# Layer norm, routed LoRA projection and multi-head latent attention over sequences

A Trainium2 kernel in raw Bass, and a series of changes to it. Each change is traced through the code, then its result is given.

The kernel loops over four sequences, and each engine runs its own instruction stream ordered by hand-placed semaphores. For each sequence, `attend` walks 80 attention slots (16 head pairs, five slots per pair) as a first body of 20 slots, a register loop and a last body with a tail. In a slot the tensor engine makes scores, the vector engine masks, negates and reduces them into `neg_max`, the scalar engine applies `Exp` and sums rows, the vector engine inverts the sums, and the pool scales `prob`. Later slots transpose `prob`, multiply it with `ckv` in `pv` and project the result. Per-slot values such as `neg_max`, `row_sum` and `inv_sum` live in rings of four entries inside the tensor `small`.

## The inputs

The reference program's inputs, by name, type and shape:

~~~text
L0_attn_hidden_states: float32 [4, 512, 512]
L0_attn_w_q_down: float32 [512, 192]
L0_attn_w_q_up_nope: float32 [192, 4096]
L0_attn_w_q_up_rope: float32 [192, 2048]
L0_attn_w_kv_down: float32 [512, 64]
L0_attn_w_k_rope: float32 [512, 64]
L0_attn_w_uk: float32 [4096, 64]
L0_attn_w_uv: float32 [4096, 64]
L0_attn_w_out: float32 [4096, 512]
L0_ffn_W_base: float32 [512, 512]
L0_ffn_b_base: float32 [512]
L0_ffn_lora_A: float32 [16, 8, 512]
L0_ffn_lora_B: float32 [16, 512, 8]
L0_ffn_router_W: float32 [16, 512]
L0_ffn_router_b: float32 [16]
L0_ffn_domain_prior: float32 [16]
L0_ffn_active: int32 [4]
~~~

## The kernel

This version passes the check below. Parts that the changes do not touch are left out, as marked.

~~~python
from contextlib import ExitStack
import numpy as np
import concourse.bass as bass
from concourse import mybir
F32 = mybir.dt.float32
F32R = mybir.dt.float32r
BF16 = mybir.dt.bfloat16
I32 = mybir.dt.int32
ALU = mybir.AluOpType
ACT = mybir.ActivationFunctionType
AX = mybir.AxisListType.X
P = 128
NB, S, D = 4, 512, 512
ST = S // P
KC = D // P
H = 32
QL, KVL, DN, DR, DV = 192, 64, 128, 64, 128
HD = KVL + DR
HALF = DR // 2
NE, R = 4, 8
NZ = NE * R
EPS_LN = 1e-5
EPS_PRIOR = 1e-12
LORA_SCALE = 16.0 / 8.0
SCORE_SCALE = float(np.float32(1.0) / np.sqrt(np.float32(DN + DR)))
MASKED = -1e30
HIGHEST = 3e38
PAIRS = H // 2
STEPS = 3 * ST
FIRST, DOWN = ST, 2 * ST
OH = D // 2
W0 = OH + NZ + NE
WB = W0 + OH
DC = QL + KVL + DR
UNITS = 5
BODY_PAIRS = 4
BODY = UNITS * BODY_PAIRS
BODIES = PAIRS // BODY_PAIRS
MEMBERS = (
# ... lines 40 to 45 left out
RING = 4
T_LAG = 3
PV_SLOT = {1: 0, 3: 1, 4: 2}
PV_GROUP = (0, 0, 1, 1, 2)
OUT_SLOT = {1: 0, 2: 1, 3: 2, 4: 3}
TAIL = UNITS + 1
ACT_BANKS = (0, 2, 4)
ACT_COPIES = (1, 1, 2, 2, 3)
DVE_COPIES = (0, 1, 1, 2, 2)
_INS = ["L0_attn_hidden_states", "L0_attn_w_q_down", "L0_attn_w_q_up_nope", "L0_attn_w_q_up_rope",
# ... lines 56 to 67 left out
    return np.ascontiguousarray(cos), np.ascontiguousarray(np.stack([sin, -sin], axis=2))
def build(nc, hidden, w_q_down, w_q_up_nope, w_q_up_rope, w_kv_down, w_k_rope, w_uk, w_uv, w_out,
          W_base, b_base, lora_A, lora_B, router_W, router_b, domain_prior, active,
          rope_cos, rope_sin, out):
    with ExitStack() as ctx:
        def sem(name):
            return ctx.enter_context(nc.semaphore(name))
        sbuf_start = (nc.sbuf_base + 31) // 32 * 32
        sbuf_end = nc.sbuf_usable_end
        cursor = [sbuf_start]
        def place(name, shape, dt, at=None):
            size = int(np.prod(shape[1:])) * mybir.dt.size(dt)
            size = (size + 31) // 32 * 32
            where = cursor if at is None else at
            t = nc.alloc_sbuf_tensor_at(name, list(shape), dt, offset=where[0])
            where[0] += size
            assert where[0] <= sbuf_end, (name, where[0] - sbuf_end)
            return t
        wb_hi = place("wb_hi", [P, KC, WB], F32R)
        wb_lo = place("wb_lo", [P, KC, WB], F32R)
        lora_up = place("lora_up", [P, D], F32R)
        wd_hi = place("wd_hi", [P, KC, DC], F32R)
        wd_lo = place("wd_lo", [P, KC, DC], F32R)
        wq1_hi = place("wq1_hi", [P, H, HD], F32R)
        wq1_lo = place("wq1_lo", [P, H, HD], F32R)
        wq2 = place("wq2", [P, H, HD], F32R)
        x_sb = place("x_sb", [P, ST, D], F32)
        cq_hi = place("cq_hi", [P, 2, S], F32R)
        cq_lo = place("cq_lo", [P, 2, S], F32R)
        kT_hi = place("kT_hi", [P, S], F32R)
        kT_lo = place("kT_lo", [P, S], F32R)
        ckv = place("ckv", [P, ST, KVL], F32)
        cos_sb = place("cos_sb", [P, ST, HALF], F32)
        sin_sb = place("sin_sb", [P, ST, 2, HALF], F32)
        ident = place("ident", [P, P], F32)
        mask = place("mask", [P, S], F32)
        small = place("small", [P, 57], F32)
        def columns(at, n):
            return small[:, at:at + n]
        prior_row, three_halves = columns(9, 4), columns(0, 1)
        logit, neg_logit_max, logit_exp, logit_sum = columns(13, 4), columns(17, 1), columns(18, 4), columns(22, 1)
        inv_logit_sum, alpha = columns(23, 1), columns(24, 4)
        neg_max = columns(28, 2 * RING).rearrange("p (r m) -> p r m", m=2)
        row_sum = columns(36, 2 * RING).rearrange("p (r m) -> p r m", m=2)
        inv_sum = columns(44, 2 * RING).rearrange("p (r m) -> p r m", m=2)
        ones, eps, minus_half = columns(52, 2), columns(54, 1), columns(55, 1)
        wait_slot = small[0:1, 56:57]
        region_a = [cursor[0]]
        wo_hi = place("wo_hi", [P, PAIRS, D], F32R)
        wo_lo = place("wo_lo", [P, PAIRS, D], F32R)
        region_b0 = cursor[0]
        nope_a = place("nope_a", [P, H, DN], F32, region_a)
        nope_b = place("nope_b", [64, H, DN], F32, region_a)
        nopeT_a = [place(f"nopeT_a{i}", [P, 4, P], F32, region_a) for i in range(2)]
        nopeT_b = [place(f"nopeT_b{i}", [P, 4, 64], F32, region_a) for i in range(2)]
        uk_sb = place("uk_sb", [P, H, KVL], F32, region_a)
        rope_a = place("rope_a", [P, H, DR], F32, region_a)
        rope_bb = place("rope_bb", [P, H, DR], F32, region_a)
        assert region_a[0] <= region_b0
        rb = [region_b0]
        wbase_nat = place("wbase_nat", [P, KC, D], F32, rb)
        lora_nat = place("lora_nat", [NZ + NE, D], F32, rb)
        up_nat = place("up_nat", [P, KC, P], F32, rb)
        up_b = place("up_b", [P, KC, NE, R], F32, rb)
        down_nat = place("down_nat", [P, KC, DC], F32, rb)
        active_sb = place("active_sb", [1, NE], I32, rb)
        router_row = place("router_row", [P, NE], F32, rb)
        prior_raw = place("prior_raw", [P, NE], F32, rb)
        bias_nat = place("bias_nat", [P, KC], F32, rb)
        rb = [region_b0]
        xn = [place(f"xn{i}", [P, D], F32, rb) for i in range(2)]
        xT_hi = [place(f"xT_hi{i}", [P, KC, P], F32R, rb) for i in range(2)]
        xT_lo = [place(f"xT_lo{i}", [P, KC, P], F32R, rb) for i in range(2)]
        za = [place(f"za{i}", [P, 2, 64], F32, rb) for i in range(2)]
        zT_hi = [place(f"zT_hi{i}", [P, P], F32R, rb) for i in range(2)]
        zT_lo = [place(f"zT_lo{i}", [P, P], F32R, rb) for i in range(2)]
        down = [place(f"down{i}", [P, 3, P], F32, rb) for i in range(2)]
        k_sin = place("k_sin", [P, 2, HALF], F32, rb)
        rb = [region_b0]
        prob = [place(f"prob{i}", [P, S], F32, rb) for i in range(RING)]
        probT = [place(f"probT{i}", [P, S], F32, rb) for i in range(RING)]
        oT_hi = [place(f"oT_hi{i}", [P, S], F32R, rb) for i in range(2)]
        oT_lo = [place(f"oT_lo{i}", [P, S], F32R, rb) for i in range(2)]
# ... lines 151 to 165 left out
        Y = [ctx.enter_context(nc.psum_tensor(f"Y{i}", [P, 2, 512], F32)) for i in range(2)]
        XZ = [ctx.enter_context(nc.psum_tensor(f"XZ{i}", [P, 2, 512], F32)) for i in range(2)]
        X, Z = [xz[:, 0, :] for xz in XZ], [xz[:, 1, :] for xz in XZ]
# ... lines 169 to 173 left out
        def f32(t):
            return t.bitcast(F32)
# ... lines 176 to 192 left out
        GATHERED = 5 * NE + 1
        def loop(eng, start, end):
            return nc.Fori(start, end, engines=(eng.engine,), hint_back_edge=True)
        def rounds(eng, n, body):
            body(0)
            with loop(eng, 1, n) as i:
                body(i)
        def pipelined(eng, opening, body, between):
            opening()
            body(0)
            between()
            with loop(eng, 1, G4 // 2 - 1) as i:
                body(i)
            body(G4 // 2 - 1)
        def final(g):
            return isinstance(g, int) and g == G4 - 1
        def first(i):
            return isinstance(i, int) and i == 0
# ... lines 211 to 276 left out
                def rotary_hi():
                    act.wait_ge(rope_in, 48)
                    nc.scalar.activation(wq2[:, :, KVL:HD], rope_bb[:], ACT.Copy)
                    nc.scalar.activation(wq1_hi[:, :, KVL:HD], rope_a[:], ACT.Copy).then_inc(rope_hi_set, 1)
                def nopeTa_copy(g, j):
                    act.wait_ge(nopeT_ps, g + 1)
                    nc.scalar.activation(nopeT_a[j][:], nopeTa_ps[j].rearrange("p (h q) -> p h q", h=4),
                                         ACT.Copy).then_inc(nopeTa_set, 1)
# ... lines 285 to 372 left out
                def rotary_lo():
                    dve.wait_ge(rope_hi_set, 1)
                    nc.vector.tensor_tensor(wq2[64:P, :, KVL:HD], rope_bb[64:P, :, :], f32(wq2[64:P, :, KVL:HD]), ALU.subtract)
                def nopeTb_copy(g, j):
                    dve.wait_ge(nopeT_ps, g + 1)
                    nc.vector.tensor_copy(nopeT_b[j][:], nopeTb_ps[j][:, 0:256].rearrange("p (h q) -> p h q", h=4)
                                          ).then_inc(nopeTb_set, 1)
# ... lines 380 to 427 left out
        probT_by_act, probT_by_dve = sem("probT_by_act"), sem("probT_by_dve")
        pv_done = sem("pv_done")
        oT_hi_set, oT_lo_set = sem("oT_hi_set"), sem("oT_lo_set")
        q_done, q_lat_set, q_rot_set, q_tok_set = sem("q_done"), sem("q_lat_set"), sem("q_rot_set"), sem("q_tok_set")
# ... lines 432 to 434 left out
        def banks_of(s, opening=False):
            if opening:
                return (Y[1], XZ[1])[s % 2]
            if s >= DOWN:
                return (Y[0], XZ[1])[s % 2]
            return (XZ[1], Y[1], Y[0])[s % 3]
        def attention(b, slot_work, tail):
            for u in range(BODY):
                slot_work(0, u)
            with loop(b[1], 1, BODIES - 1) as g:
                for u in range(BODY):
                    slot_work(g, u)
            for u in range(BODY + tail):
                slot_work(BODIES - 1, u)
        def known(g, u, least):
            return not isinstance(g, int) or BODY * g + u >= least
        def within(g, u, most):
            return not isinstance(g, int) or BODY * g + u <= most
        def output_index(g, p):
            return (BODY_PAIRS // 2) * g + (p - 3) // 2
        def copy_probT(eng, do, b, g, v):
            pair = 16 * b + BODY_PAIRS * g + v // UNITS
            eng.wait_ge(probT_done, 80 * b + BODY * g + v + 1)
            if known(g, v, RING):
                w = v - RING
                eng.wait_ge(pv_done, 3 * (16 * b + BODY_PAIRS * g + w // UNITS) + PV_GROUP[w % UNITS] + 1)
            if eng.engine == nc.scalar.engine:
                do.activation(probT[v % RING][:], probT_ps[v % 2][:], ACT.Copy).then_inc(probT_by_act, 1)
            else:
                do.tensor_copy(probT[v % RING][:], probT_ps[v % 2][:]).then_inc(probT_by_dve, 1)
        SLOTS = UNITS * PAIRS
        LAST_PAIR = PAIRS - 1
        with nc.Block() as block:
            @block.sync
            def _(sp):
                def sequence(b, last):
                    if not last:
                        sp.wait_ge(scores_ps, SLOTS * (b + 1))
                        for t in range(ST):
                            sp.dma_start(x_next[:, t, :], hidden[bass.ds(b + 1, 1), t * P:(t + 1) * P, :]
# ... lines 475 to 496 left out
            def _(pool):
                def z_constants():
                    for i in range(2):
                        pad = ident[:, 0:2 * (63 - NZ)].rearrange("p (a z) -> p a z", a=2)
                        nc.gpsimd.tensor_tensor(za[i][:, :, NZ + 1:64], pad, pad, ALU.subtract)
                        nc.gpsimd.tensor_tensor(za[i][:, :, NZ], ones, ones, ALU.mult)
                        last = nc.gpsimd.tensor_tensor(zT_lo[i][:], ident[:], ident[:], ALU.subtract)
                    last.then_inc(z_static, 1)
                def rough_deviations(group, s, n):
                    pool.wait_ge(var_set, group + 1)
                    nc.gpsimd.tensor_tensor(var_eps[:, s:s + n], moments[:, s:s + n, 1],
                                            eps.broadcast_to([P, n]), ALU.add).then_inc(eps_added, 1)
                    pool.wait_ge(eps_added, group + 1)
                    nc.gpsimd.tensor_tensor(rough[:, s:s + n], var_eps[:, s:s + n],
                                            minus_half.broadcast_to([P, n]), ALU.pow).then_inc(rough_set, 1)
# ... lines 512 to 525 left out
                def halves(b, n, half):
                    m = 32 * b + 2 * n + half
                    pool.wait_ge(q_rot_set, m + 1)
                    rot = q_tok[:, :, :, KVL:HD].rearrange("p t h (k f) -> p (t h) k f", k=2)
                    nc.gpsimd.tensor_tensor(rot, rot, q_sin[:, :, ::-1, :], ALU.add).then_inc(q_tok_set, 1)
# ... lines 531 to 545 left out
                def attend(b):
                    def work(g, u):
                        if u % UNITS in (0, 2) and within(g, u, UNITS * LAST_PAIR - 1):
                            halves(b, BODY_PAIRS * g + u // UNITS + 1, (u % UNITS) // 2)
                        if within(g, u, SLOTS - 1):
                            n = 80 * b + BODY * g + u
                            pool.wait_ge(inv_sum_set, n + 1)
                            for m, (_, i, c) in enumerate(MEMBERS[u % UNITS]):
                                w = (i + 1) * P
                                last = nc.gpsimd.tensor_tensor(prob[u % RING][:, c:c + w], prob[u % RING][:, c:c + w],
                                                               inv_sum[:, u % RING, m:m + 1].broadcast_to([P, w]),
                                                               ALU.mult)
                            last.then_inc(prob_scaled, 1)
# ... lines 559 to 566 left out
            def _(pe):
                def transpose_x(b, s):
                    pe.wait_ge(xn_set, 12 * b + 8 + s + 1)
                    for c in range(KC):
                        last = nc.tensor.transpose(X[0][:, c * P:(c + 1) * P],
                                                   xn[s % 2][:, c * P:(c + 1) * P], ident[:])
                    last.then_inc(xT_ps, 1)
# ... lines 574 to 605 left out
                def transpose_z(b, s):
                    pe.wait_ge(za_set, 8 * b + 4 + s + 1)
                    nc.tensor.transpose(Z[0][:, 0:P], za[s % 2][:].rearrange("p a z -> p (a z)"),
                                        ident[:]).then_inc(zT_ps, 1)
# ... lines 610 to 666 left out
                def q_products(b, n, half, opening):
                    m = 32 * b + 2 * n + half
                    if not opening:
                        pe.wait_ge(q_lat_set, m)
                        pe.wait_ge(q_rot_set, m)
                    cols = [w[:, bass.ds(2 * n, 2), :].rearrange("p h r -> p (h r)") for w in (wq1_hi, wq1_lo, wq2)]
                    for tt in range(2):
                        rows = slice((2 * half + tt) * P, (2 * half + tt + 1) * P)
                        parts = ((cq_hi[:, 0, rows], cols[0]), (cq_hi[:, 0, rows], cols[1]), (cq_lo[:, 0, rows], cols[0]),
                                 (cq_hi[:, 1, rows], cols[2]), (cq_lo[:, 1, rows], cols[2]))
                        for j, (c, w) in enumerate(parts):
                            last = nc.tensor.matmul(q_ps[:, tt * 256:(tt + 1) * 256], c, w, start=(j == 0), stop=(j == 4))
                    last.then_inc(q_done, 1)
# ... lines 680 to 691 left out
                def scores(b, g, u):
                    n = 80 * b + BODY * g + u
                    pair = 16 * b + BODY_PAIRS * g + u // UNITS
                    if u % UNITS == 0:
                        pe.wait_ge(qT_hi_set, 2 * pair + 2)
                        pe.wait_ge(qT_lo_set, 2 * pair + 2)
                    if known(g, u, 2):
                        pe.wait_ge(prob_set, n - 1)
                    par = (u // UNITS) % 2
# ... lines 701 to 708 left out
                def bank_copies(b, g, v):
                    pair = 16 * b + BODY_PAIRS * g + v // UNITS
                    return 3 * pair + ACT_COPIES[v % UNITS], 2 * pair + DVE_COPIES[v % UNITS]
                def transpose_probs(b, g, v):
                    pe.wait_ge(prob_scaled, 80 * b + BODY * g + v + 1)
                    if known(g, v, 2):
                        by_act, by_dve = bank_copies(b, g, v - 2)
                        if (v - 2) % UNITS in ACT_BANKS:
                            pe.wait_ge(probT_by_act, by_act)
                        else:
                            pe.wait_ge(probT_by_dve, by_dve)
                    for h, i, c in MEMBERS[v % UNITS]:
                        for j in range(i + 1):
                            at = slice(c + j * P, c + (j + 1) * P)
                            last = nc.tensor.transpose(probT_ps[v % 2][:, at], prob[v % RING][:, at], ident[:])
                    last.then_inc(probT_done, 1)
                def pv(b, g, p, group):
                    pair = 16 * b + BODY_PAIRS * g + p
                    banks = [k for k in range(UNITS) if PV_GROUP[k] == group]
                    by_act, by_dve = bank_copies(b, g, UNITS * p + banks[-1])
                    pe.wait_ge(probT_by_act, by_act)
                    pe.wait_ge(probT_by_dve, by_dve)
                    if group == 0 and known(g, UNITS * p, UNITS):
                        pe.wait_ge(oT_hi_set, pair)
                        pe.wait_ge(oT_lo_set, pair)
                    where = {}
                    for k in banks:
                        for h, i, c in MEMBERS[k]:
                            where[i, h] = (probT[(UNITS * p + k) % RING], c)
                    for i in sorted({i for i, _ in where}, reverse=True):
                        for j in range(i + 1):
                            for h in range(2):
                                src, c = where[i, h]
                                last = nc.tensor.matmul(o_ps[64 * h:64 * h + 64, i * P:(i + 1) * P], ckv[:, j, :],
                                                        src[:, c + j * P:c + (j + 1) * P], start=(j == 0), stop=(j == i),
                                                        tile_position=(0, 64 * h))
                    last.then_inc(pv_done, 1)
                def output(b, g, two, t):
                    n = 32 * b + 4 * two + t
                    if t == 0:
                        pe.wait_ge(oT_hi_set, 16 * b + 2 * two + 2)
                        pe.wait_ge(oT_lo_set, 16 * b + 2 * two + 2)
                    if not (isinstance(two, int) and two == 0 and t == 0):
                        pe.wait_ge(y_added, n)
                    for k in range(2):
                        last = output_products(two, t, k, out_ps)
                    last.then_inc(y_ps, 1)
                def output_products(two, t, k, bank):
                    rows = slice(t * P, (t + 1) * P)
                    w_hi, w_lo = (w[:, bass.ds(2 * two + k, 1), :].rearrange("p a o -> p (a o)") for w in (wo_hi, wo_lo))
                    for j, (o, w) in enumerate(((oT_hi, w_hi), (oT_hi, w_lo), (oT_lo, w_hi))):
                        last = nc.tensor.matmul(bank, o[k][:, rows], w, start=(k == 0 and j == 0), stop=(k == 1 and j == 2))
                    return last
                def last_outputs(b):
                    two = PAIRS // 2 - 1
                    pe.wait_ge(y_added, 32 * b + 4 * two)
                    pe.wait_ge(oT_hi_set, 16 * b + PAIRS - 1)
                    pe.wait_ge(oT_lo_set, 16 * b + PAIRS - 1)
                    for t in range(ST - 1):
                        output_products(two, t, 0, last_out_ps[t])
                    pe.wait_ge(oT_hi_set, 16 * b + PAIRS)
                    pe.wait_ge(oT_lo_set, 16 * b + PAIRS)
                    for t in range(ST):
                        if t == ST - 1:
                            output_products(two, t, 0, last_out_ps[t])
                        output_products(two, t, 1, last_out_ps[t]).then_inc(y_ps, 1)
                def attend(b):
                    def work(g, u):
                        k, p = u % UNITS, u // UNITS
                        if within(g, u, SLOTS - 1):
                            scores(b, g, u)
                        queries = within(g, u, UNITS * LAST_PAIR - 1)
                        n = BODY_PAIRS * g + p + 1
                        if k in (0, 2) and queries:
                            q_products(b, n, k // 2, False)
                        if known(g, u, T_LAG) and within(g, u, SLOTS - 1 + T_LAG):
                            transpose_probs(b, g, u - T_LAG)
                        if k in PV_SLOT and known(g, u, UNITS):
                            pv(b, g, p - 1, PV_SLOT[k])
                        if p % 2 == 1 and k in OUT_SLOT and known(g, u, 3 * UNITS) and within(g, u, SLOTS - 1):
                            output(b, g, output_index(g, p), OUT_SLOT[k])
                        if k in (1, 3) and queries:
                            q_transposes(b, n, k // 2, False)
                    attention((b, pe), work, TAIL)
                    last_outputs(b)
                steps(-1, FIRST, STEPS)
                with loop(pe, 0, NB - 1) as b:
                    attend(b)
                    steps(b, 0, STEPS)
                attend(NB - 1)
                steps(NB - 1, 0, FIRST)
            @block.scalar
            def _(act):
                def xT_high(b, s):
                    act.wait_ge(xT_ps, 12 * b + 8 + s + 1)
                    nc.scalar.activation(xT_hi[s % 2][:].rearrange("p c q -> p (c q)"), X[0],
                                         ACT.Copy).then_inc(xT_hi_set, 1)
                def z_high(b, s):
                    act.wait_ge(zT_ps, 8 * b + 4 + s + 1)
                    nc.scalar.activation(zT_hi[s % 2][:], Z[0][:, 0:P], ACT.Copy).then_inc(zT_hi_set, 1)
                def gate_exponentials(b, s):
                    act.wait_ge(max_set, 8 * b + 4 + s + 1)
                    nc.scalar.activation(logit_exp, logit, ACT.Exp, bias=neg_logit_max, scale=1.0,
                                         accum_out=logit_sum).then_inc(logit_exp_set, 1)
                def down_copies(b, s):
                    t, d = s - DOWN, 4 * (b + 1) + s - DOWN
                    act.wait_ge(k_cos_set, d + 1)
                    flat, bank = down[s % 2][:].rearrange("p a r -> p (a r)"), banks_of(s, first(b + 1))[:, 0, :]
                    nc.scalar.activation(flat[:, 0:QL], bank[:, 0:QL], ACT.Copy)
                    nc.scalar.activation(flat[:, QL:2 * P + KVL], bank[:, P:QL + KVL], ACT.Copy)
                    nc.scalar.activation(ckv[:, t, :], bank[:, QL:QL + KVL], ACT.Copy).then_inc(down_set, 1)
                def ckT_high(b, s):
                    bank = banks_of(s, first(b + 1))[:, 1, :]
                    rows = slice((s - DOWN) * P, (s - DOWN + 1) * P)
                    act.wait_ge(ckT_ps, 4 * (b + 1) + s - DOWN + 1)
                    nc.scalar.activation(cq_hi[:, :, rows], bank[:, 0:2 * P].rearrange("p (a q) -> p a q", a=2), ACT.Copy)
                    nc.scalar.activation(kT_hi[:, rows], bank[:, 2 * P:3 * P], ACT.Copy,
                                         scale=SCORE_SCALE).then_inc(ckT_hi, 1)
                def output_hi(g):
                    act.wait_ge(outw_ps, g + 1)
                    nc.scalar.activation(wo_hi[:, 2 * g:2 * g + 2, :], Y[0][:], ACT.Copy).then_inc(outw_hi, 1)
                def steps(b, start, end):
                    xT_high(b, start)
                    for s in range(start, end):
                        if s > start:
                            (z_high if s <= DOWN else ckT_high)(b, s - 1)
                        if s < DOWN:
                            gate_exponentials(b, s)
                        if s + 1 < end:
                            xT_high(b, s + 1)
                        if start == FIRST:
                            output_hi(s - FIRST)
                        if s >= DOWN:
                            down_copies(b, s)
                    if end == FIRST:
                        z_high(b, end - 1)
                    else:
                        q_latent(b + 1, 0, 0)
                        ckT_high(b, end - 1)
                        qT_high(b + 1, 0, 0, 0)
                        q_latent(b + 1, 0, 1)
                        qT_high(b + 1, 0, 1, 0)
                def q_latent(b, n, half):
                    m = 32 * b + 2 * n + half
                    act.wait_ge(q_rot_set, m + 1)
                    if not (isinstance(n, int) and n == 0 and half == 0):
                        act.wait_ge(qT_done, m)
                    nc.scalar.activation(q_tok[:, :, :, 0:KVL].rearrange("p t h r -> p (t h) r"),
                                         q_ps.rearrange("p (a r) -> p a r", r=HD)[:, :, 0:KVL],
                                         ACT.Copy).then_inc(q_lat_set, 1)
                def qT_high(b, n, half, par):
                    act.wait_ge(qT_done, 32 * b + 2 * n + half + 1)
                    nc.scalar.activation(qT_hi[par][:, :, half * 256:(half + 1) * 256],
                                         qT_ps.rearrange("p (h q) -> p h q", h=2), ACT.Copy).then_inc(qT_hi_set, 1)
                def oT_high(b, g, p):
                    act.wait_ge(pv_done, 3 * (16 * b + BODY_PAIRS * g + p - 1))
                    if known(g, UNITS * p, 4 * UNITS):
                        act.wait_ge(y_ps, 32 * b + ST * ((BODY_PAIRS // 2) * g + (p - 4) // 2) + ST)
                    nc.scalar.activation(oT_hi[p % 2][:], o_ps, ACT.Copy).then_inc(oT_hi_set, 1)
                def attend(b):
                    def work(g, u):
                        k, p = u % UNITS, u // UNITS
                        n1 = BODY_PAIRS * g + p + 1
                        queries = within(g, u, UNITS * LAST_PAIR - 1)
                        if k == 0 and known(g, u, 2 * UNITS):
                            oT_high(b, g, p)
                        if k in (2, 4) and queries:
                            qT_high(b, n1, k // 2 - 1, (p + 1) % 2)
                        if k in (1, 3) and queries:
                            q_latent(b, n1, k // 2)
                        if within(g, u, SLOTS - 1):
                            n = 80 * b + BODY * g + u
                            act.wait_ge(neg_max_set, n + 1)
                            if known(g, u, RING):
                                act.wait_ge(probT_done, n - RING + 1)
                            for m, (_, i, c) in enumerate(MEMBERS[k]):
                                w = (i + 1) * P
                                last = nc.scalar.activation(prob[u % RING][:, c:c + w], score_ps[u % 2][:, c:c + w],
                                                            ACT.Exp, bias=neg_max[:, u % RING, m:m + 1], scale=-1.0,
                                                            accum_out=row_sum[:, u % RING, m:m + 1])
                            last.then_inc(prob_set, 1)
                        v = u - T_LAG
                        if known(g, u, T_LAG) and within(g, u, SLOTS - 1 + T_LAG) and v % UNITS in ACT_BANKS:
                            copy_probT(act, nc.scalar, b, g, v)
                    attention((b, act), work, TAIL)
                steps(-1, FIRST, STEPS)
                with loop(act, 0, NB - 1) as b:
                    attend(b)
                    steps(b, 0, STEPS)
                attend(NB - 1)
                steps(NB - 1, 0, FIRST)
            @block.vector
            def _(dve):
                def source(b, s):
                    return x_next if FIRST <= s < DOWN and not first(b + 1) else x_sb
                def row_stats(b, s, before=None):
                    if before is not None:
                        dve.wait_ge(stats_set, before)
                    if FIRST <= s < DOWN:
                        dve.wait_ge(x_in[s - FIRST], 16 * (b + 2))
                    nc.vector.bn_stats(stats[:, s % ST, :], source(b, s)[:, s % ST, :]).then_inc(stats_set, 1)
                def row_moments(s):
                    return nc.vector.bn_aggr(moments[:, s, :], stats[:, s % ST, :])
                def deviations(group, s, n, roughs):
                    at = slice(s, s + n)
                    dve.wait_ge(rough_set, roughs)
                    nc.vector.tensor_tensor(newton[:, at], rough[:, at], rough[:, at], ALU.mult).then_inc(newton_set, 1)
                    dve.wait_ge(newton_set, 3 * group + 1)
                    nc.vector.tensor_tensor(newton[:, at], newton[:, at], var_eps[:, at], ALU.mult).then_inc(newton_set, 1)
                    dve.wait_ge(newton_set, 3 * group + 2)
                    nc.vector.tensor_scalar(newton[:, at], newton[:, at], -0.5, 1.5, ALU.mult, ALU.add).then_inc(newton_set, 1)
                    dve.wait_ge(newton_set, 3 * group + 3)
                    nc.vector.tensor_tensor(rstd[:, at], newton[:, at], rough[:, at], ALU.mult).then_inc(rstd_set, 1)
                    dve.wait_ge(rstd_set, group + 1)
                def norm(b, s, start):
                    if s >= start + 2:
                        dve.wait_ge(xT_ps, 12 * b + 8 + s - 1)
                    nc.vector.tensor_scalar(xn[s % 2][:], source(b, s)[:, s % ST, :], moments[:, s, 0:1],
                                            rstd[:, s:s + 1], ALU.subtract, ALU.mult).then_inc(xn_set, 1)
# ... lines 928 to 934 left out
                def gate_logits(b, s):
                    f = 8 * b + 4 + s
                    dve.wait_ge(z_ps, f + 1)
                    nc.vector.tensor_tensor(logit, banks_of(s, first(b + 1))[:, 0, OH + NZ:W0], prior_row, ALU.add).then_inc(logit_set, 1)
                    dve.wait_ge(logit_set, f + 1)
                    nc.vector.reduce_max(neg_logit_max, logit, AX, negate=True).then_inc(max_set, 1)
# ... lines 941 to 958 left out
                def z_low(b, s):
                    dve.wait_ge(zT_hi_set, 8 * b + 4 + s + 1)
                    nc.vector.tensor_tensor(zT_lo[s % 2][0:64, :], Z[0][0:64, 0:P], f32(zT_hi[s % 2][0:64, :]),
                                            ALU.subtract).then_inc(zT_lo_set, 1)
# ... lines 963 to 990 left out
                def output_lo(g):
                    dve.wait_ge(outw_hi, g + 1)
                    nc.vector.tensor_tensor(wo_lo[:, 2 * g:2 * g + 2, :], Y[0][:], f32(wo_hi[:, 2 * g:2 * g + 2, :]),
                                            ALU.subtract).then_inc(outw_lo, 1)
                def steps(b, start, end):
# ... lines 996 to 1049 left out
                    else:
                        q_rotary(b + 1, 0, 0)
                        ckT_low(b, end - 1)
                        qT_low(b + 1, 0, 0, 0)
                        q_rotary(b + 1, 0, 1)
                        qT_low(b + 1, 0, 1, 0)
                def q_rotary(b, n, half):
                    m = 32 * b + 2 * n + half
                    dve.wait_ge(q_done, m + 1)
                    if not (isinstance(n, int) and n == 0 and half == 0):
                        dve.wait_ge(qT_done, m)
                    for tt in range(2):
                        t = 2 * half + tt
                        q = q_ps[:, tt * 256:(tt + 1) * 256].rearrange("p (h r) -> p h r", h=2)[:, :, KVL:HD] \
                            .rearrange("p h (k f) -> p h k f", k=2)
                        nc.vector.tensor_tensor(q_tok[:, tt, :, KVL:HD].rearrange("p h (k f) -> p h k f", k=2), q,
                                                cos_sb[:, t, :].unsqueeze(1).unsqueeze(1).broadcast_to([P, 2, 2, HALF]),
                                                ALU.mult)
                        last = nc.vector.tensor_tensor(q_sin[:, 2 * tt:2 * tt + 2, :, :], q,
                                                       sin_sb[:, t, :, :].unsqueeze(1).broadcast_to([P, 2, 2, HALF]),
                                                       ALU.mult)
                    last.then_inc(q_rot_set, 1)
                def qT_low(b, n, half, par):
                    dve.wait_ge(qT_hi_set, 32 * b + 2 * n + half + 1)
                    at = slice(half * 256, (half + 1) * 256)
                    nc.vector.tensor_tensor(qT_lo[par][:, :, at], qT_ps.rearrange("p (h q) -> p h q", h=2),
                                            f32(qT_hi[par][:, :, at]), ALU.subtract).then_inc(qT_lo_set, 1)
                def inverse_sums(b, g, v):
                    n = 80 * b + BODY * g + v
                    dve.wait_ge(prob_set, n + 1)
                    k = len(MEMBERS[v % UNITS])
                    nc.vector.reciprocal(inv_sum[:, v % RING, 0:k], row_sum[:, v % RING, 0:k]).then_inc(inv_sum_set, 1)
                def add_output(b, two, t, bank=out_ps):
                    dve.wait_ge(y_ps, 32 * b + 4 * two + t + 1)
                    nc.vector.tensor_tensor(x_sb[:, t, :], bank, x_sb[:, t, :], ALU.add).then_inc(y_added, 1)
                def last_outputs(b, more):
                    count = 12 * b + 8 + (ST if more else 0)
                    for t in range(ST):
                        if t in (1, 2):
                            dve.wait_ge(stats_set, count + t)
                        add_output(b, PAIRS // 2 - 1, t, last_out_ps[t])
                        if t in (1, 2):
                            done = row_moments(t - 1)
                            if t == 2:
                                done.then_inc(var_set, 1)
                        if t < 2:
                            dve.wait_ge(y_added, 32 * b + 29 + t)
                            row_stats(b, t)
                    deviations(1 + 3 * b, 0, 2, GROUPS_0 + GROUPS * b + (2 if more else 1))
                def next_stats(b):
                    count = 12 * b + 8
                    for s in range(FIRST, DOWN):
                        row_stats(b, s, count + s - FIRST if s > FIRST else None)
                        if s > FIRST:
                            row_moments(s - 1)
                    dve.wait_ge(stats_set, count + ST)
                def attend(b, more):
                    def work(g, u):
                        k, p = u % UNITS, u // UNITS
                        last_slot = first(BODIES - 1 - g) and u == BODY + TAIL - 1
                        if last_slot and more:
                            next_stats(b)
                        n1 = BODY_PAIRS * g + p + 1
                        queries = within(g, u, UNITS * LAST_PAIR - 1)
                        if k in (2, 4) and queries:
                            qT_low(b, n1, k // 2 - 1, (p + 1) % 2)
                        if within(g, u, SLOTS - 1):
                            dve.wait_ge(scores_ps, 80 * b + BODY * g + u + 1)
                            nc.vector.memset(wait_slot, 0.0)
                            for m, (_, i, c) in enumerate(MEMBERS[k]):
                                w = (i + 1) * P
                                bank = score_ps[u % 2][:, c:c + w]
                                last = nc.vector.tensor_tensor_reduce(bank, bank, mask[:, S - w:S], -1.0, HIGHEST,
                                                                      ALU.add, ALU.min, neg_max[:, u % RING, m:m + 1])
                            last.then_inc(neg_max_set, 1)
                        if k in (0, 2) and queries:
                            q_rotary(b, n1, k // 2)
                        if k == 0 and known(g, u, 2 * UNITS):
                            dve.wait_ge(oT_hi_set, 16 * b + BODY_PAIRS * g + p - 1)
                            nc.vector.tensor_tensor(oT_lo[p % 2][:], o_ps, f32(oT_hi[p % 2][:]),
                                                    ALU.subtract).then_inc(oT_lo_set, 1)
                        if last_slot and more:
                            row_moments(DOWN - 1).then_inc(var_set, 1)
                        v = u - T_LAG
                        if known(g, u, T_LAG) and within(g, u, SLOTS - 1 + T_LAG) and v % UNITS not in ACT_BANKS:
                            copy_probT(dve, nc.vector, b, g, v)
                        if within(g, u, SLOTS - 1):
                            inverse_sums(b, g, u)
                        if p % 2 == 1 and k in OUT_SLOT and known(g, u, 3 * UNITS) and within(g, u, SLOTS - 1):
                            add_output(b, output_index(g, p), OUT_SLOT[k])
                    attention((b, dve), work, TAIL)
                dve.wait_ge(mask_set, 1)
                steps(-1, FIRST, STEPS)
                with loop(dve, 0, NB - 1) as b:
                    attend(b, True)
                    last_outputs(b, True)
                    steps(b, 0, STEPS)
                attend(NB - 1, False)
                last_outputs(NB - 1, False)
                steps(NB - 1, 0, FIRST)
def kernel(**inputs):
    import numpy as _np
    import concourse.bacc as _bacc
    from concourse import mybir as _mybir
    from concourse.bass_utils import run_bass_kernel_spmd as _run
    nc = _bacc.Bacc("TRN2", target_bir_lowering=False, num_devices=1, dynamic_dma_scratch_size=8192)
    arrays, args = {}, []
    for name in _INS:
        a = _np.ascontiguousarray(inputs[name])
        arrays[f"in_{name}_dram"] = a
        args.append(nc.dram_tensor(f"in_{name}_dram", a.shape, _mybir.dt.from_np(a.dtype), kind="ExternalInput").ap())
    for name, a in zip(("rope_cos", "rope_sin"), rope_tables()):
        arrays[f"in_{name}_dram"] = a
        args.append(nc.dram_tensor(f"in_{name}_dram", a.shape, F32, kind="ExternalInput").ap())
    args.append(nc.dram_tensor("out_0_dram", (NB, S, D), F32, kind="ExternalOutput").ap())
    build(nc, *args)
    r = _run(nc, [arrays], core_ids=[0])
    return r.results[0]["out_0_dram"]
~~~

## The check

Each version is built for the chip and then run in the instruction-level simulator with its race detector on. The run must end, and the outputs must be finite and agree with the reference within bounds. A version can fail by a data race (a PSUM bank conflict among them), a semaphore race, a deadlock, NaN or inf, wrong values, a read of memory that it has not written, or a refusal by the build. The simulator fills memory that was never written with NaN and refuses most reads of bytes that still belong to an earlier tile.

## Change 1, to the kernel above

This one passes the check and is taken as given; a later change starts from it.

~~~diff
--- before.py
+++ after.py
@@ -101,7 +101,7 @@
         sin_sb = place("sin_sb", [P, ST, 2, HALF], F32)
         ident = place("ident", [P, P], F32)
         mask = place("mask", [P, S], F32)
-        small = place("small", [P, 57], F32)
+        small = place("small", [P, 60], F32)
         def columns(at, n):
             return small[:, at:at + n]
         prior_row, three_halves = columns(9, 4), columns(0, 1)
~~~

## Change 2, on top of change 1

~~~diff
--- before.py
+++ after.py
@@ -111,7 +111,7 @@
         row_sum = columns(36, 2 * RING).rearrange("p (r m) -> p r m", m=2)
         inv_sum = columns(44, 2 * RING).rearrange("p (r m) -> p r m", m=2)
         ones, eps, minus_half = columns(52, 2), columns(54, 1), columns(55, 1)
-        wait_slot = small[0:1, 56:57]
+        wait_slots = small[0:1, 56:60]
         region_a = [cursor[0]]
         wo_hi = place("wo_hi", [P, PAIRS, D], F32R)
         wo_lo = place("wo_lo", [P, PAIRS, D], F32R)
@@ -1111,17 +1111,19 @@
                             next_stats(b)
                         n1 = BODY_PAIRS * g + p + 1
                         queries = within(g, u, UNITS * LAST_PAIR - 1)
-                        if k in (2, 4) and queries:
-                            qT_low(b, n1, k // 2 - 1, (p + 1) % 2)
                         if within(g, u, SLOTS - 1):
                             dve.wait_ge(scores_ps, 80 * b + BODY * g + u + 1)
-                            nc.vector.memset(wait_slot, 0.0)
+                            nc.vector.memset(wait_slots[:, u % RING:u % RING + 1], 0.0)
                             for m, (_, i, c) in enumerate(MEMBERS[k]):
                                 w = (i + 1) * P
                                 bank = score_ps[u % 2][:, c:c + w]
                                 last = nc.vector.tensor_tensor_reduce(bank, bank, mask[:, S - w:S], -1.0, HIGHEST,
                                                                       ALU.add, ALU.min, neg_max[:, u % RING, m:m + 1])
                             last.then_inc(neg_max_set, 1)
+                        if known(g, u, 1) and within(g, u, SLOTS):
+                            inverse_sums(b, g, u - 1)
+                        if k in (2, 4) and queries:
+                            qT_low(b, n1, k // 2 - 1, (p + 1) % 2)
                         if k in (0, 2) and queries:
                             q_rotary(b, n1, k // 2)
                         if k == 0 and known(g, u, 2 * UNITS):
@@ -1133,8 +1135,6 @@
                         v = u - T_LAG
                         if known(g, u, T_LAG) and within(g, u, SLOTS - 1 + T_LAG) and v % UNITS not in ACT_BANKS:
                             copy_probT(dve, nc.vector, b, g, v)
-                        if within(g, u, SLOTS - 1):
-                            inverse_sums(b, g, u)
                         if p % 2 == 1 and k in OUT_SLOT and known(g, u, 3 * UNITS) and within(g, u, SLOTS - 1):
                             add_output(b, output_index(g, p), OUT_SLOT[k])
                     attention((b, dve), work, TAIL)
~~~

The change computes a slot's `inverse_sums` in the next slot, moves `qT_low` after the score reduction, and rotates the memset over four `wait_slots`. Two things are to be checked: whether `inv_sum_set` still counts every bank once and in order, body edges and tail included, and whether each reuse of `neg_max` and `wait_slots` is ordered after the earlier accesses.

`known(g, u, 1)` drops the call at slot 0, and slot 1 handles bank 0. In the loop `g` is a register, so `u = 0` passes `v = -1`: `n` becomes `80 * b + BODY * g - 1`, and -1 gives 3 modulo `RING` and 4 modulo `UNITS`, as slot 20g - 1 does. At `g = 3`, `within(g, u, SLOTS)` admits `u = 20`, which handles bank 79. `inv_sum_set` thus gets 80 increments per sequence in bank order, and the pool's wait for `n + 1` names its own bank.

A `neg_max` or `wait_slots` entry returns after four slots. Before slot u writes it, slot u - 1 has called `inverse_sums` for bank u - 2, whose `prob_set` wait covers the `Exp` reads through that bank. That `Exp` waited for `neg_max_set`, raised by slot u - 2's last reduction. The Trainium skill's PSUM page calls the vector queue strict FIFO, so slot u - 4's memset and reductions precede it.

Between sequences, the tail call for bank 79 waits for all 80 `prob_set` increments, which covers the next slots 0 to 3.

Verdict: it passes the check.

Result: the version passed the check.

## Change 3, on top of change 2

~~~diff
--- before.py
+++ after.py
@@ -1135,6 +1135,8 @@
                         v = u - T_LAG
                         if known(g, u, T_LAG) and within(g, u, SLOTS - 1 + T_LAG) and v % UNITS not in ACT_BANKS:
                             copy_probT(dve, nc.vector, b, g, v)
+                        if within(g, u, SLOTS - 1):
+                            inverse_sums(b, g, u)
                         if p % 2 == 1 and k in OUT_SLOT and known(g, u, 3 * UNITS) and within(g, u, SLOTS - 1):
                             add_output(b, output_index(g, p), OUT_SLOT[k])
                     attention((b, dve), work, TAIL)
~~~

The change adds a call of `inverse_sums` for the current slot after `copy_probT`, beside the call for the previous slot. Two things are to be checked: whether `inv_sum_set` reaching `n + 1` means that the reciprocals of bank `n` are written when `attend` on the pool reads them, and whether no write of `inv_sum` overlaps the pool's reads of that ring entry.

`inverse_sums` raises `inv_sum_set` once per call. Slot 0 now calls it for bank 0 after the place of `copy_probT`. Slot 1 calls it for bank 0 again after its score reduction, then for bank 1. The increments run 0, 0, 1, 1 by bank, while the pool waits for `n + 1`. A count of 2 therefore releases bank 1 before its reciprocal exists.

That release needs the second increment, so the instruction carrying it is met first: slot 1's reciprocal, which rewrites `inv_sum[:, 0, 0:k]`. Its wait, `dve.wait_ge(prob_set, n + 1)`, is the one slot 0 already passed. The `Exp` behind it waited for `neg_max_set`, so it covers vector work only through slot 0's reduction. Slot 0's reciprocal comes after that, behind `q_rotary`, and signals `inv_sum_set`, a semaphore for the pool.

The Trainium skill's VectorE page says the drain between vector operations is no data-visibility fence. The two writes of ring entry 0 are unordered, a data race. Both store the same values, so a chip would not be harmed by this pair alone.

Verdict: it fails with a data race.

Result: the version failed with a data race.

~~~text
RaceCondition: Single-core race (core 0)
WRITE(small_67) without proper synchronization with prior op WRITE(small_67) which is DVE instruction #160, but this WRITE is only synchronized with DVE instructions through #155.
Prior Instruction I-8969 : DVE Reciprocal wait:S[prob_set]>=R[DVE_tmp_8951] out=[dt.float32@small_67_set+44:[[60, 128], [1, 1]]] in=[dt.float32@small_67_set+36:[[60, 128], [1, 1]]]  update:S[inv_sum_set]++1
Current Instruction I-8976 : DVE Reciprocal wait:S[prob_set]>=R[DVE_tmp_8951] out=[dt.float32@small_67_set+44:[[60, 128], [1, 1]]] in=[dt.float32@small_67_set+36:[[60, 128], [1, 1]]]  update:S[inv_sum_set]++1
~~~

## Change 4, on top of change 2

~~~diff
--- before.py
+++ after.py
@@ -783,8 +783,8 @@
                             q_products(b, n, k // 2, False)
                         if known(g, u, T_LAG) and within(g, u, SLOTS - 1 + T_LAG):
                             transpose_probs(b, g, u - T_LAG)
-                        if k in PV_SLOT and known(g, u, UNITS):
-                            pv(b, g, p - 1, PV_SLOT[k])
+                        if k == PV_SLOT and known(g, u, UNITS):
+                            pv(b, g, p - 1)
                         if p % 2 == 1 and k in OUT_SLOT and known(g, u, 3 * UNITS) and within(g, u, SLOTS - 1):
                             output(b, g, output_index(g, p), OUT_SLOT[k])
                         if k in (1, 3) and queries:
@@ -861,7 +861,7 @@
                     nc.scalar.activation(qT_hi[par][:, :, half * 256:(half + 1) * 256],
                                          qT_ps.rearrange("p (h q) -> p h q", h=2), ACT.Copy).then_inc(qT_hi_set, 1)
                 def oT_high(b, g, p):
-                    act.wait_ge(pv_done, 3 * (16 * b + BODY_PAIRS * g + p - 1))
+                    act.wait_ge(pv_done, 16 * b + BODY_PAIRS * g + p - 1)
                     if known(g, UNITS * p, 4 * UNITS):
                         act.wait_ge(y_ps, 32 * b + ST * ((BODY_PAIRS // 2) * g + (p - 4) // 2) + ST)
                     nc.scalar.activation(oT_hi[p % 2][:], o_ps, ACT.Copy).then_inc(oT_hi_set, 1)
@@ -884,7 +884,7 @@
                             for m, (_, i, c) in enumerate(MEMBERS[k]):
                                 w = (i + 1) * P
                                 last = nc.scalar.activation(prob[u % RING][:, c:c + w], score_ps[u % 2][:, c:c + w],
-                                                            ACT.Exp, bias=neg_max[:, u % RING, m:m + 1], scale=-1.0,
+                                                            ACT.Exp, bias=neg_max[:, u % RING, m:m + 1], scale=1.0,
                                                             accum_out=row_sum[:, u % RING, m:m + 1])
                             last.then_inc(prob_set, 1)
                         v = u - T_LAG
~~~

The change compares `k` with `PV_SLOT` and calls `pv` without a group, waits for one `pv_done` per pair in `oT_high`, and sets the `Exp` scale to 1.0. Two things are to be checked: whether the `Exp` scale matches the sign of the scores left in `score_ps`, and whether `pv` advances `pv_done` as `oT_high` and `copy_probT` expect.

`tensor_tensor_reduce` adds `mask` to the scores, scales by `-1.0`, writes the result back to `bank`, and collects `neg_max` with `ALU.min`. So `score_ps` holds negated masked scores, and `neg_max` is minus the row maximum. The Trainium skill's ScalarE page gives an activation as `func(scale * in + bias)`. A scale of -1.0 yields score minus maximum, at most 0. With `scale=1.0` an entry masked by `MASKED = -1e30` stands as +1e30, and its exponential is beyond fp32. A query block `i` meets key blocks 0 to `i` (`for j in range(i + 1)`), so the attention is causal and `mask[:, S - w:S]` ends in the diagonal block. A causal diagonal block has 128 * 127 / 2 = 8,128 masked entries, so slot 0's `Exp` on `score_ps[0]` already produces infinities.

`k == PV_SLOT` compares an integer with a dictionary and is never true. `pv` is never called, its missing `group` argument never matters, and `pv_done` stays 0. In slot 7 `copy_probT` for `v = 4` waits for `PV_GROUP[0] + 1`, which is 1, and would block for good.

That wait lies seven slots later. Slot 0's `Exp` needs only `neg_max_set` at 1, so the non-finite values are met first.

Verdict: it produces NaN or inf.

Result: the version produced NaN or inf.

~~~text
NonfiniteError: dt.float32@XZ0_set:[[1024, 128], [1, 512]]_acted has 8129 nonfinite elements, 12.40386962890625%
~~~
